# A change to a kernel

A Trainium2 kernel in raw Bass. Each change is traced through the code before it is run; then its result is given, and at the end why.

## The inputs

From the reference program:

~~~python
kernel_name = 'mk_flamingo_gated_d4_seqx_r8_634b9e'
~~~

The reference program's inputs, by name, type and shape:

~~~text
x: float32 [8, 128, 512]
ctx_4096: float32 [8, 128, 512]
pos_BxS2: int32 [8, 128]
mask_BxSxS2_ik0: int32 [8, 128, 128]
g_xattn: float32 [4]
g_ffn: float32 [4]
L0_xattn_Wq: float32 [1536, 512]
L0_xattn_Wk: float32 [384, 512]
L0_xattn_Wv: float32 [384, 512]
L0_xattn_Wo: float32 [512, 1536]
L0_ffn_W_base: float32 [512, 512]
L0_ffn_gate_W: float32 [8, 512]
L0_ffn_A: float32 [8, 8, 512]
L0_ffn_B: float32 [8, 512, 8]
L1_ffn_W_base: float32 [512, 512]
L1_ffn_b_base: float32 [512]
L1_ffn_enc0: float32 [32, 512]
L1_ffn_enc1: float32 [8, 512]
L1_ffn_coefs0: float32 [3, 512, 32]
L1_ffn_coefs1: float32 [3, 512, 8]
L1_ffn_mask0: bool [3, 512, 32]
L1_ffn_mask1: bool [3, 512, 8]
L2_xattn_Wq: float32 [512, 4096]
L2_xattn_Wk: float32 [512, 1024]
L2_xattn_Wv: float32 [512, 1024]
L2_xattn_Wo: float32 [4096, 512]
L2_ffn_W_base: float32 [512, 512]
L2_ffn_b_base: float32 [512]
L2_ffn_W_router: float32 [8, 512]
L2_ffn_lora_A: float32 [8, 16, 512]
L2_ffn_lora_B: float32 [8, 512, 16]
L3_xattn_Wq: float32 [4096, 512]
L3_xattn_Wk: float32 [1024, 512]
L3_xattn_Wv: float32 [1024, 512]
L3_xattn_Wd: float32 [512, 4096]
L3_ffn_W_base: float32 [512, 512]
L3_ffn_b_base: float32 [512]
L3_ffn_W_gate: float32 [8, 512]
L3_ffn_W_thr: float32 [512]
L3_ffn_b_thr: float32 [1]
L3_ffn_A_w: float32 [8, 16, 512]
L3_ffn_B_w: float32 [8, 512, 16]
~~~

## The kernel

This version passes the check below. Parts that the changes do not touch are left out, as marked.

~~~python
from contextlib import ExitStack
import numpy as np
import concourse.bass as bass
from concourse import mybir
from concourse.alu_op_type import AluOpType as ALU
F32 = mybir.dt.float32
F32R = mybir.dt.float32r
I32 = mybir.dt.int32
U8 = mybir.dt.uint8
ACT = mybir.ActivationFunctionType
X_AXIS = mybir.AxisListType.X
B, P, D = 8, 128, 512
T = B * P
C = D // P
HALF = 4
GH = 4
# ... lines 17 to 33 left out
NORM_BANK = {"A0": 6, "F0": 0, "F1": 2, "A2": 2, "F2": 0, "A3": 2, "F3": 0}
NORM_BANKS = {"F1": 1}
# ... lines 36 to 84 left out
    def last_use(self, i, t):
        kind = {0: ("Q", 0), 1: ("K", 1), 2: ("Q", 1), 3: ("W", 1), 4: ("Q", 2)}[t]
        return max(n for n, task in enumerate(self.order) if task[3:5] == kind and task[5] <= i) + 1
    def kinds(self, want, b, pro):
        n = lambda k: sum(1 for kind, _ in self.fill[k] if kind in want)
        if pro:
            return sum(n(k) for k in range(3, b))
        return sum(n(k) for k in range(3, 8)) + sum(n(k) for k in range(b))
    def kinds_group(self, want):
        return sum(1 for f in self.fill.values() for kind, _ in f if kind in want)
    def index(self, want, g, b, k, when=NOW):
        if self.packed:
            return sum(1 for t in self.order[:self.place(g, b, k, when)] if t[3] in want)
        inside = sum(1 for kind, _ in self.fill[b][:k] if kind in want)
        base = self.kinds(want, b, when != NOW) + inside
        return base if when == PROLOGUE else self.kinds_group(want) * g + base
    def tile(self, g, b, k, when=NOW):
        if self.packed:
            n = self.place(g, b, k, when)
            return n, n % 2
        base = self.off[b] + k if when == NOW else self.prologue.index((b, k))
        return (base if when == PROLOGUE else self.per_group * g + base), base % 2
    def bank_user(self, i, b, k, when):
        if not self.packed:
            user = self.two_before(b, k, when)
            if user is None:
                return None
            pb, pk, pw = user
            kind = self.fill[pb][pk][0]
            return kind, self.index("KQ" if kind in "KQ" else kind, i, pb, pk, pw)
        n = self.place(i, b, k, when) - 2
        if n < 0:
            return None
        kind, ahead = self.order[n][3], self.order[:n]
        if kind == "W":
            return kind, sum(1 for t in ahead if t[3] == "W" or t[3] == "K" and t[5] % 2)
        return kind, sum(1 for t in ahead if t[3] in ("KQ" if kind in "KQ" else kind))
    def two_before(self, b, k, when):
        seq = self.prologue if when == PROLOGUE else [(s, j) for s in range(8) for j in range(len(self.fill[s]))]
        n = seq.index((b, k)) - 2
        if n >= 0:
            return seq[n] + (when,)
        if when == PROLOGUE:
            return None
        return self.prologue[n] + (BEFORE,)
    def ready(self, want, g, half):
        if self.packed:
            return sum(1 for t in self.order if t[3] in want and
                       (t[5] < g or t[5] == g and (half == 1 or self.half[t[1]] == 0)))
        if half == 1:
            return g * self.kinds_group(want) + self.kinds(want, 3, False)
        return g * self.kinds_group(want) + self.kinds(want, 7, True)
def build(nc, inp, out):
    ctx = ExitStack()
    with ctx:
        sem = lambda name: ctx.enter_context(nc.semaphore(name))
        cursor = [384]
        def region(size):
            at = cursor[0]
            cursor[0] += (size + 31) // 32 * 32
            return at
        def at(name, shape, dt, offset):
            return nc.alloc_sbuf_tensor_at(name, shape, dt, offset=offset)
        def new(name, shape, dt):
            size = int(np.prod(shape[1:])) * (1 if dt == U8 else 4)
            return at(name, shape, dt, region(size))
        x = new("x", [P, B, D], F32)
# ... lines 152 to 159 stand in the diff
        probs = new("probs", [P, GH * 2 * P], F32)
        ot_hi = new("ot_hi", [P, GH * P], F32R)
        ot_lo = new("ot_lo", [P, GH * P], F32R)
        vt = new("vt", [P, HALF * P], F32)
        xn = new("xn", [P, 2, D], F32)
        bias = new("bias", [P, D], F32)
        consts = new("consts", [P, 2 * P + NE + C], F32)
        ident, blk = consts[:, 0:P], consts[:, P:2 * P]
        iota8, pidx = consts[:, 2 * P:2 * P + NE], consts[:, 2 * P + NE:]
        kc = new("kc", [P, B, 16], F32)
        gates = new("gates", [P, 8], F32)
        tg = new("tg", [P, 8], F32)
        stats = new("stats", [P, SLOTS, 6], F32)
        mv = new("mv", [P, SLOTS, 2], F32)
        ve = new("ve", [P, SLOTS], F32)
        rstd = new("rstd", [P, SLOTS], F32)
        minus_half = new("minus_half", [P, 1], F32)
        negmax = new("negmax", [P, 2, GH], F32)
        nbias = new("nbias", [P, 2, GH], F32)
        st = new("st", [P, GH * P], F32)
        sums = new("sums", [P, 2, GH], F32)
        rsums = new("rsums", [P, 2, GH], F32)
        gt = new("gt", [P, 16, QUAD, NE], F32)
        gl = new("gl", [P, B, NE + 2], F32)
        thr = new("thr", [P, 8], F32)
        bthr = new("bthr", [P, 1], F32)
        assert cursor[0] <= nc.sbuf_usable_end
        Lq = [Layer("L0", 4, 96, 2, False, 0), Layer("L2", 8, 128, 1, True, 4), Layer("L3", 8, 128, 1, True, 6)]
        for L in Lq:
            n, hd, s = L.name, L.hd, L.sources
            kv = B * s * P * 4
            vb = B * s * hd * 4
            at_q, at_o = (r_wo, r_wq) if n == "L2" else (r_wq, r_wo)
            L.wq_hi = at(f"wq_hi{n}", [P, L.chunks, C, P], F32R, at_q)
            L.wq_lo = at(f"wq_lo{n}", [P, L.chunks, C, P], F32R, at_q + 8192)
            L.wkv_hi = at(f"wkv_hi{n}", [P, 2, C, P], F32R, r_wkv)
            L.wkv_lo = at(f"wkv_lo{n}", [P, 2, C, P], F32R, r_wkv + 4096)
            L.wo_hi = at(f"wo_hi{n}", [P, L.chunks, D], F32R, at_o)
            L.wo_lo = at(f"wo_lo{n}", [P, L.chunks, D], F32R, at_o + 8192)
            L.q_hi = at(f"q_hi{n}", [P, GH, T], F32R, r_q)
            L.q_lo = at(f"q_lo{n}", [P, GH, T], F32R, r_q + 16384)
            L.k_hi = at(f"k_hi{n}", [P, B, s, P], F32R, r_k)
            L.k_lo = at(f"k_lo{n}", [P, B, s, P], F32R, r_k + kv)
            L.v_hi = at(f"v_hi{n}", [P, B, s, hd], F32R, r_v)
            L.v_lo = at(f"v_lo{n}", [P, B, s, hd], F32R, r_v + vb)
            L.pt_hi = at(f"pt_hi{n}", [P, s, GH * P], F32R, r_pt)
            L.pt_lo = at(f"pt_lo{n}", [P, s, GH * P], F32R, r_pt + s * 2048)
        vw = {(0, 0): at("vw00", [P, HALF * P], F32, r_wq + 6144), (1, 0): at("vw10", [P, HALF * P], F32, r_wq + 14336),
              (0, 1): xn[:, 1], (1, 1): at("vw11", [P, HALF * P], F32, r_wo + 6144)}
        rope_a = at("rope_a", [P, 2, D], F32, r_pt + 4096)
        rope_b = at("rope_b", [P, D], F32, r_pt + 8192)
        cos2 = at("cos2", [P, T], F32, r_k + 8192)
        sin2 = at("sin2", [P, T], F32, r_k + 12288)
        rot3 = at("rot3", [P, 2, P], F32, r_k + 8192)
        mask2 = at("mask2", [P, B, P], F32, r_v + 8192)
        mask3 = at("mask3", [P, 1, P], F32, r_k + 8192 + 1024)
        mask_in = at("mask_in", [P, B, P], I32, r_v)
        FF = []
        for f, er, extra in ((0, 64, 0), (1, 0, 0), (2, 128, 0), (3, 128, 2)):
            n = er + NE + extra
            at_w = r_wo if f == 2 else r_wq
            at_a = r_wkv if f == 0 else r_k + 9728
            at_hi, at_lo, at_h = (r_q, r_q + 2048, r_q + 4096) if f == 0 else (r_q + 6144, r_q + 10240, r_q + 14336)
            FF.append(dict(
                f=f, er=er, cols=n,
                wt_hi=at(f"wt_hi{f}", [P, C, D], F32R, at_w),
                wt_lo=at(f"wt_lo{f}", [P, C, D], F32R, at_w + 8192),
                ag_hi=at(f"ag_hi{f}", [P, C, n], F32R, at_a) if er else None,
                ag_lo=at(f"ag_lo{f}", [P, C, n], F32R, at_a + 2208) if er else None,
                lb_hi=at(f"lb_hi{f}", [P, D], F32R, at_hi) if er else None,
                lb_lo=at(f"lb_lo{f}", [P, D], F32R, at_lo) if er else None,
                hw=at(f"hw{f}", [P, QUAD, P], F32, at_h) if er else None))
        ct_raw = at("ct_raw", [P, C, T], F32, r_q + 16384)
# ... lines 233 to 239 stand in the diff
        kvs_hi = at("kvs_hi", [P, B, P], F32R, r_q + 26624)
        kvs_lo = at("kvs_lo", [P, B, P], F32R, r_wo + 12288)
        sel = at("sel", [P, B, B * 8], F32R, r_q + 14336)
        spread = at("spread", [B * 8, B, P], F32R, r_q + 6144)
        tab_raw = at("tab_raw", [P, C, 2, P], F32, r_wo)
        tab_hi = at("tab_hi", [P, C, 2, P], F32R, r_wo + 4096)
        tab_lo = at("tab_lo", [P, C, 2, P], F32R, r_wo + 8192)
        pos_i = at("pos_i", [P, T], I32, r_k + 8192)
        pos_f = at("pos_f", [P, T], F32, r_k)
        pos_n = at("pos_n", [P, T], F32, r_k + 4096)
        onehot = [at(f"onehot{c}", [P, T], F32R, place)
                  for c, place in enumerate((r_v + 4096, r_v + 8192, r_k + 8192, r_k + 12288))]
        four = at("four", [P, C, D], F32, r_q + 16384)
        cf_in = at("cf_in", [P, C, 3, 40], F32, r_q + 24576)
        cm_in = at("cm_in", [P, C, 3, 40], I32, r_q + 26496)
        cm_f = at("cm_f", [P, C, 3, 40], F32, r_q + 28416)
        ws = at("ws", [P, C, 40], F32, r_q + 30336)
        enc = at("enc", [40, D], F32, r_q + 10240)
        gk = at("gk", [40, D], F32, r_q + 12288)
        bcs = at("bcs", [P, 2, D], F32, r_q + 16384)
        rec = at("rec", [B * 8, 2, D // 2], F32, r_q + 20480)
        rec_hi = at("rec_hi", [B * 8, 2, D // 2], F32R, r_q + 22528)
        rec_lo = at("rec_lo", [B * 8, 2, D // 2], F32R, r_q + 24576)
        strip = lambda ap, b: ap[:, :, b * P:(b + 1) * P]
        ps = ctx.enter_context(nc.psum_tensor("ps", [P, 8, 512], F32))
        S_BANK, T_BANK, ST_BANK, O_BANK, Y_BANK = 2, 4, 5, 6, 7
        for L in Lq:
            L.s_proj = sem(f"{L.name}_proj")
            L.s_rope = sem(f"{L.name}_rope") if L.rope else None
            L.s_rsum = sem(f"{L.name}_rsum") if L.rope else None
            L.s_qk_head = sem(f"{L.name}_qk_head")
            L.s_qk = sem(f"{L.name}_qk")
            L.s_w = sem(f"{L.name}_w")
            L.s_v_head = sem(f"{L.name}_v_head")
            L.s_v = sem(f"{L.name}_v")
            L.s_s = sem(f"{L.name}_s")
            L.s_kq = sem(f"{L.name}_kq") if L.rope else None
            L.s_st = sem(f"{L.name}_st") if L.rope else None
            L.s_smax = sem(f"{L.name}_smax")
            L.s_nb = None if L.rope else sem(f"{L.name}_nb")
            L.s_e = sem(f"{L.name}_e")
            L.s_rs = sem(f"{L.name}_rs")
            L.s_p = sem(f"{L.name}_p")
            L.s_t = sem(f"{L.name}_t")
            L.s_pt_head = sem(f"{L.name}_pt_head")
            L.s_pt = sem(f"{L.name}_pt")
            L.s_o = sem(f"{L.name}_o")
            L.s_o_head = sem(f"{L.name}_o_head")
            L.s_ot = sem(f"{L.name}_ot")
            L.s_y = sem(f"{L.name}_y")
            L.s_x = sem(f"{L.name}_x")
        raw_in = [sem(f"raw_in{i}") for i in range(RAW)]
        w_head = sem("w_head")
        w_done = sem("w_done")
        x_in = [sem(f"x_in{j}") for j in range(B // 2)]
        ct_in = [sem(f"ct_in{h}") for h in range(2)]
        ct_head, ct_done, ct_rest = sem("ct_head"), sem("ct_done"), sem("ct_rest")
        cst_in, cst, sel_dma, sel_done = sem("cst_in"), sem("cst"), sem("sel_dma"), sem("sel_done")
        g_in, g_tanh = sem("g_in"), sem("g_tanh")
        ln_var, ln_rstd, ln_xn = sem("ln_var"), sem("ln_rstd"), sem("ln_xn")
        ln_sh = sem("ln_sh")
        ln_t, ln_head, ln_done = sem("ln_t"), sem("ln_head"), sem("ln_done")
        chain = sem("chain")
        pchain = sem("pchain")
        f_h, f_ev, f_t, f_y = sem("f_h"), sem("f_ev"), sem("f_t"), sem("f_y")
        f_nmax, f_exp, f_hw = sem("f_nmax"), sem("f_exp"), sem("f_hw")
        f_thead, f_tdone, f_x = sem("f_thead"), sem("f_tdone"), sem("f_x")
# ... lines 307 to 345 left out
        def triple(pe, dst, l_hi, l_lo, r_hi, r_lo, start, stop):
            pe.matmul(dst, l_hi, r_hi, start=start, stop=False)
            pe.matmul(dst, l_hi, r_lo, start=False, stop=False)
            return pe.matmul(dst, l_lo, r_hi, start=False, stop=stop)
        block = ctx.enter_context(nc.Block())
        @block.sync
        def _(sp):
# ... lines 353 to 415 left out
            def context(c, h):
                half = slice(h * HALF * P, (h + 1) * HALF * P)
# ... lines 418 to 459 left out
            sp.dma_start(pos_i[:], inp["pos"].broadcast_to([P, T])).then_inc(pos_in, 16)
# ... lines 461 to 485 left out
        def _(pe):
            def norm_transpose(phase, b):
# ... lines 488 to 497 left out
                for c in range(C):
                    mm = pe.transpose(ps[:, NORM_BANK[phase] + b % NORM_BANKS.get(phase, 2), c * P:(c + 1) * P],
                                      xn[:, b % 2, c * P:(c + 1) * P], ident)
                mm.then_inc(ln_t, 1)
            def attention(L, phase):
                base, hd, after = W_BASE[phase], L.hd, "F" + phase[1]
                def fillers(b, i, when=NOW, only=None):
                    half = L.half[b]
                    tok = slice(half * HALF * P, (half + 1) * HALF * P)
                    ahead = 0 if when == PROLOGUE or b < 3 else 1
                    for k, (kind, n) in enumerate(L.tasks(i, b, when)):
# ... lines 509 to 522 left out
                        if kind == "V":
                            pe.wait_ge(L.s_w, L.index("V", i, b, k, when) + 1)
                            rows = vw[n, half] if L.packed and L.owner(i, b, when) % 2 else vt
                            for j in range(HALF):
                                mm = pe.transpose(ps[:, bank, j * hd:(j + 1) * hd], rows[0:hd, j * P:(j + 1) * P],
                                                  ident[0:hd, 0:hd])
                            mm.then_inc(L.s_proj, 1)
# ... lines 530 to 544 left out
                        src_hi, src_lo = (xt_hi, xt_lo) if kind == "Q" or n == 1 else (ct_hi, ct_lo)
                        w_hi, w_lo = {"Q": (L.wq_hi[:, n], L.wq_lo[:, n]), "K": (L.wkv_hi[:, 0], L.wkv_lo[:, 0]),
                                      "W": (L.wkv_hi[:, 1], L.wkv_lo[:, 1])}[kind]
                        for c in range(C):
                            mm = triple(pe, ps[:, bank, :], w_hi[:, c, :], w_lo[:, c, :],
                                        src_hi[:, c, tok], src_lo[:, c, tok], c == 0, c == C - 1)
                        mm.then_inc(L.s_proj, 1)
                def keys_queries(b, i, ahead=0):
# ... lines 553 to 556 left out
                    tok = slice(b * P, (b + 1) * P)
                    out = ps[:, ST_BANK, :].rearrange("p (h t) -> p h t", h=GH)
                    triple(pe, out, L.k_hi[:, b, 0], L.k_lo[:, b, 0], L.q_hi[:, :, tok], L.q_lo[:, :, tok],
                           True, True).then_inc(L.s_kq, 1)
                def scores(b, i):
                    bank = S_BANK + (b % 2 if L.sources == 1 else 0)
                    pe.wait_ge(L.s_e, B * i + b + 1)
                    if L.rope:
                        pe.wait_ge(L.s_st, B * i + b + 1)
                        for h in range(GH):
                            mm = pe.transpose(ps[:, bank, h * P:(h + 1) * P], st[:, h * P:(h + 1) * P], ident)
                        mm.then_inc(L.s_s, 1)
# ... lines 569 to 571 left out
                    for h in range(GH):
                        at_ = ps[:, bank + h * L.keys // 512, (h * L.keys) % 512:(h * L.keys) % 512 + L.keys]
                        mm = triple(pe, at_, L.q_hi[0:hd, h, b * P:(b + 1) * P], L.q_lo[0:hd, h, b * P:(b + 1) * P],
                                    L.k_hi[0:hd, b].rearrange("p s k -> p (s k)"),
                                    L.k_lo[0:hd, b].rearrange("p s k -> p (s k)"), True, True)
                    mm.then_inc(L.s_s, 1)
                def transposes(b, i):
# ... lines 579 to 581 left out
                    for h in range(GH):
                        for s in range(L.sources):
                            at_ = (h * L.sources + s) * P + (b % 2 * GH * P if L.rope else 0)
                            mm = pe.transpose(ps[:, T_BANK + s, h * P:(h + 1) * P], probs[:, at_:at_ + P], ident)
                    mm.then_inc(L.s_t, 1)
                def heads_out(b, i):
# ... lines 588 to 592 left out
                    for s in range(L.sources):
                        mm = triple(pe, ps[0:hd, O_BANK, :], L.v_hi[:, b, s], L.v_lo[:, b, s],
                                    L.pt_hi[:, s], L.pt_lo[:, s], s == 0, s == L.sources - 1)
                    mm.then_inc(L.s_o, 1)
                def out_proj(b, i):
# ... lines 598 to 603 left out
                    for h in range(L.chunks):
                        mm = triple(pe, ps[:, Y_BANK, :], ot_hi[:, h * P:(h + 1) * P],
                                    ot_lo[:, h * P:(h + 1) * P], L.wo_hi[:, h], L.wo_lo[:, h],
                                    h == 0, h == L.chunks - 1)
                    mm.then_inc(L.s_y, 1)
# ... lines 609 to 810 left out
                def groups():
                    if L.packed:
                        three_groups()
                    else:
                        with pe.Fori(0, L.groups - 1) as i:
                            group(i)
                steps = Steps()
                steps.scores, steps.transposes, steps.heads_out, steps.out_proj = scores, transposes, heads_out, out_proj
                steps.keys_queries, steps.fillers, steps.begin, steps.groups = keys_queries, fillers, begin, groups
                return steps
            def gates(f, b):
                rows, phase, F = slice(b * P, (b + 1) * P), f"F{f}", FF[f]
                pe.wait_ge(ln_done, LNT[phase] + b + 1)
                if b == 0:
                    pe.wait_ge(w_done, W_BASE[phase] + 1)
                if b >= 2:
                    pe.wait_ge(f_ev, FM[f] + b - 1)
                for c in range(C):
                    mm = triple(pe, ps[:, 2 + b % 2, 0:F["cols"]], xt_hi[:, c, rows], xt_lo[:, c, rows],
                                F["ag_hi"][:, c], F["ag_lo"][:, c], c == 0, c == C - 1)
                mm.then_inc(f_h, 1)
            def products(f, b):
                F, base, phase = FF[f], W_BASE[f"F{f}"], f"F{f}"
                rows = slice(b * P, (b + 1) * P)
                pe.wait_ge(ln_done, LNT[phase] + b + 1)
                if b == 0:
                    pe.wait_ge(w_done, base + (C + 1 if F["er"] else C))
                if b >= 4:
                    pe.wait_ge(f_x, FN[f] + b - 3)
                elif f == 0:
                    pe.wait_ge(Lq[0].s_x, B * Lq[0].groups + 1)
                elif f == 1:
                    pe.wait_ge(rot_out, b + 1)
                else:
                    L = Lq[f - 1]
                    pe.wait_ge((L.s_pt, L.s_st, L.s_ot, L.s_x)[b], B * L.groups + (1 if b == 3 else 0))
                for c in range(C):
                    mm = triple(pe, ps[:, 4 + b % 4, :], xt_hi[:, c, rows], xt_lo[:, c, rows],
                                F["wt_hi"][:, c], F["wt_lo"][:, c], c == 0, c == C - 1 and not F["er"])
                if not F["er"]:
                    mm.then_inc(f_y, 1)
            def turn(f, q):
                pe.wait_ge(f_hw, FQ[f] + q + 1)
                pe.wait_ge(ln_done, LNT[f"F{f}"] + 7 + q)
                for j in range(QUAD):
                    mm = pe.transpose(ps[0:FF[f]["er"], q, j * P:(j + 1) * P], FF[f]["hw"][:, j, 0:FF[f]["er"]], ident)
                mm.then_inc(f_t, 1)
            def experts(f, b):
                F, j = FF[f], slice(b % QUAD * P, (b % QUAD + 1) * P)
                er = F["er"]
                if b % QUAD == 0:
                    pe.wait_ge(f_tdone, FQ[f] + b // QUAD + 1)
                if b == 0:
                    pe.wait_ge(w_done, W_BASE[f"F{f}"] + C + 2)
                triple(pe, ps[:, 4 + b % 4, :], ot_hi[0:er, j], ot_lo[0:er, j], F["lb_hi"][0:er],
                       F["lb_lo"][0:er], False, True).then_inc(f_y, 1)
            def key_turn(b):
                pe.wait_ge(k_exp, b + 1)
                if b >= 2:
                    pe.wait_ge(k_done, b - 1)
                for c in range(C):
                    mm = pe.transpose(ps[:, 2 + b % 2, c * P:(c + 1) * P],
                                      probs[:, b % 2 * D + c * P:b % 2 * D + (c + 1) * P], ident)
                mm.then_inc(k_t, 1)
            def key_products(b):
                pe.wait_ge(k_done, b + 1)
# ... lines 877 to 886 stand in the diff
                pe.wait_ge(sel_done, 1)
                if h == 0:
                    pe.wait_ge(f_ev, FM[0] + 7)
                else:
                    pe.wait_ge(we_done, C)
                for k in range(B):
                    b, part = HALF * h + k // 2, slice(k % 2 * 2, k % 2 * 2 + 2)
                    pe.wait_ge(a_done, b + 1)
                    pe.matmul(ps[0:B * 8, bank, 0:D // 2], sel[:, k], strip(xt_hi, b)[:, part], start=k == 0, stop=False)
                    mm = pe.matmul(ps[0:B * 8, bank, 0:D // 2], sel[:, k], strip(xt_lo, b)[:, part], start=False,
                                   stop=k == B - 1)
                mm.then_inc(a_den, 1)
            def spread_out(b):
                h = b // HALF
                pe.wait_ge(sel_done, 2)
                pe.wait_ge(a_rdone, h + 1)
                if b == 0:
                    pe.wait_ge(we_done, 3)
                else:
                    pe.wait_ge(a_copy, b)
                for part in range(2):
                    k, cols = b % HALF * 2 + part, slice(part * D // 2, (part + 1) * D // 2)
                    pe.matmul(ps[:, 1, cols], spread[:, k], rec_hi[:, h], start=True, stop=False)
                    mm = pe.matmul(ps[:, 1, cols], spread[:, k], rec_lo[:, h], start=False, stop=True)
                mm.then_inc(a_bc, 1)
            def numerators(b):
                pe.wait_ge(k_kvdone, 1)
                pe.wait_ge(a_done, b + 1)
                if b == 0:
                    pe.wait_ge(f_ev, FM[0] + B)
                else:
                    pe.wait_ge(a_x, b)
                triple(pe, ps[:, 3, :], kvs_hi[:, b], kvs_lo[:, b], strip(xt_hi, b), strip(xt_lo, b),
                       True, True).then_inc(a_num, 1)
            def rope_table(k):
                t, tok = k // 2, slice(k % 2 * 512, (k % 2 + 1) * 512)
                pe.wait_ge(tab_done, 1)
                pe.wait_ge(oh, C)
                pe.wait_ge(f_x, 5 + k)
                for c in range(C):
                    pe.matmul(ps[:, 4 + k, :], tab_hi[:, c, t], onehot[c][:, tok], start=c == 0, stop=False)
                    mm = pe.matmul(ps[:, 4 + k, :], tab_lo[:, c, t], onehot[c][:, tok], start=False, stop=c == C - 1)
                mm.then_inc(oh_mm, 1)
            def l1_coefficients():
                pe.wait_ge(four_in, 64)
                pe.wait_ge(ws_done, 1)
                pe.wait_ge(f_tdone, 1)
                for c in range(C):
                    mm = pe.matmul(ps[0:40, 0, :], ws[:, c], four[:, c], start=c == 0, stop=c == C - 1)
                mm.then_inc(gk_mm, 1)
            def l1_weight(c):
                pe.wait_ge(gk_done, 1)
                if c == 0:
                    pe.wait_ge(f_tdone, 2)
                elif c >= 2:
                    pe.wait_ge(we_done, c - 1)
                pe.matmul(ps[:, 1 - c % 2, :], enc[:, c * P:(c + 1) * P], gk[:], start=True, stop=True).then_inc(we_mm, 1)
            def middle(a2, a3):
                last = Lq[1].groups - 1
                a2.scores(0, last)
                a2.keys_queries(1, last)
                a2.fillers(0, last, only=0)
                a2.keys_queries(2, last)
                a2.scores(1, last)
                a2.transposes(0, last)
                a2.fillers(0, last, only=1)
# ... lines 953 to 1320 left out
        def _(v):
            links = [0]
            def link(ins):
                links[0] += 1
                ins.then_inc(chain, 1)
                v.wait_ge(chain, links[0])
            def norm_stats(phase, b):
                n = LN[phase] + b
                at_ = b % SLOTS
                link(v.bn_stats(stats[:, at_], x[:, b]))
                link(v.bn_aggr(mv[:, at_], stats[:, at_]))
# ... lines 1332 to 1335 left out
            def norm_rows(phase, b):
# ... lines 1337 to 1341 left out
                v.tensor_scalar(xn[:, b % 2], x[:, b], mv[:, at_, 0:1], rstd[:, at_:at_ + 1],
                                ALU.subtract, ALU.mult).then_inc(ln_xn, 1)
            def norm_shift(phase, b):
                at_ = b % SLOTS
                v.wait_ge(ln_rstd, LN[phase] + b + 1)
                v.tensor_scalar(ve[:, at_:at_ + 1], mv[:, at_, 0:1], rstd[:, at_:at_ + 1], -1.0,
                                ALU.mult, ALU.mult).then_inc(ln_sh, 1)
            def norm_tail(phase, b):
                n = LNT[phase] + b
                v.wait_ge(ln_head, n + 1)
                cols = slice(b * P, (b + 1) * P)
# ... lines 1353 to 1358 left out
            def context_tail(p):
                half, chunks = slice(p // 2 * HALF * P, (p // 2 + 1) * HALF * P), slice(p % 2 * 2, p % 2 * 2 + 2)
                v.wait_ge(ct_head, p + 1)
                v.tensor_tensor(ct_lo[:, chunks, half], ct_raw[:, chunks, half], ct_hi[:, chunks, half],
                                ALU.subtract).then_inc(ct_done, 1)
            def scale_bias(f):
                v.wait_ge(b_in, 16 * (FB[f] + 1))
                v.tensor_scalar(bias[:], bias[:], tg[:, 2 * f + 1:2 * f + 2], None, ALU.mult).then_inc(b_tg, 1)
            def attention(L, phase):
                hd, after = L.hd, "F" + phase[1]
                def evacuate(b, k, i, when=NOW):
                    kind, n = L.tasks(i, b, when)[k]
                    half = L.half[b]
                    batches = slice(half * HALF, (half + 1) * HALF)
# ... lines 1373 to 1382 left out
                    if not L.rope:
# ... lines 1384 to 1389 left out
                        tok = slice(half * HALF * P, (half + 1) * HALF * P)
                        v.tensor_tensor(L.q_lo[0:hd, n, tok], ps[0:hd, bank, :], L.q_hi[0:hd, n, tok], ALU.subtract)
                        part = slice((P - hd) * n, (P - hd) * (n + 1))
                        v.tensor_tensor(L.q_lo[part, GH - 1, tok], ps[hd:P, bank, :], L.q_hi[part, GH - 1, tok],
# ... lines 1394 to 1403 left out
                    if L.name == "L2":
                        tok = slice(half * 512, (half + 1) * 512)
                        cos, sin = view(cos2[:, tok]), view(sin2[:, tok])
                    else:
                        cos, sin = (rot3[:, j:j + 1, :].to_broadcast([P, HALF, P]) for j in range(2))
                    v.tensor_tensor(view(rope_a[:, a]), view(ps[:, bank, :]), cos, ALU.mult)
                    v.tensor_tensor(view(rope_b[0:hp]), view(ps[hp:P, bank, :]), sin[0:hp], ALU.mult)
                    v.tensor_tensor(view(rope_b[hp:P]), view(ps[0:hp, bank, :]), sin[hp:P],
                                    ALU.mult).then_inc(L.s_rope, 1)
                def row_max(b, i):
# ... lines 1414 to 1416 left out
                    v.tensor_reduce(negmax[:, b % 2], sc, X_AXIS, ALU.max, negate=True).then_inc(L.s_smax, 1)
# ... lines 1418 to 1420 left out
                    v.tensor_scalar(nbias[:, b % 2], negmax[:, b % 2], L.scale, None, ALU.mult).then_inc(L.s_nb, 1)
                def masked(b, i, ahead=0):
# ... lines 1423 to 1426 left out
                    v.tensor_tensor(st[:].rearrange("p (h t) -> p h t", h=GH),
                                    ps[:, ST_BANK, :].rearrange("p (h t) -> p h t", h=GH),
                                    m.to_broadcast([P, GH, P]), ALU.add).then_inc(L.s_st, 1)
                def row_sum(b, i):
                    v.wait_ge(L.s_e, B * i + b + 1 + (2 // L.sources))
                    v.reciprocal(rsums[:, b % 2], sums[:, b % 2]).then_inc(L.s_rs, 1)
# ... lines 1433 to 1436 left out
                def ot_tail(b, i):
                    v.wait_ge(L.s_o_head, B * i + b + 1)
                    whole = L.chunks * P
                    ins = v.tensor_tensor(ot_lo[0:hd, 0:whole], ps[0:hd, O_BANK, 0:whole], ot_hi[0:hd, 0:whole],
                                          ALU.subtract)
                    if L.packed:
                        for c in range(L.chunks):
                            part, cols = slice((P - hd) * c, (P - hd) * (c + 1)), slice(c * P, (c + 1) * P)
                            ins = v.tensor_tensor(ot_lo[hd:P, cols], ps[part, O_BANK, whole:], ot_hi[hd:P, cols],
                                                  ALU.subtract)
                    ins.then_inc(L.s_ot, 1)
                def residual(b, i):
                    v.wait_ge(L.s_y, B * i + b + 1)
                    v.scalar_tensor_tensor(out=x[:, b], in0=ps[:, Y_BANK, :], scalar=tg[:, L.gate:L.gate + 1],
                                           in1=x[:, b], op0=ALU.mult, op1=ALU.add).then_inc(L.s_x, 1)
# ... lines 1452 to 1692 left out
            spread8 = lambda col: col.unsqueeze(2).to_broadcast([P, QUAD, NE])
            def logits(f, q):
                v.wait_ge(f_ev, FM[f] + QUAD * (q + 1))
                got = gl[:, q * QUAD:(q + 1) * QUAD, 0:NE]
                link(v.tensor_reduce(gt[:, 1, :, 0], got, X_AXIS, ALU.max))
                v.tensor_tensor(gt[:, 2], got, spread8(gt[:, 1, :, 0]), ALU.subtract).then_inc(f_nmax, 1)
            def top2_gate(f, q, part):
                e, iota = gt[:, 0], iota8.unsqueeze(1).to_broadcast([P, QUAD, NE])
                if part == 0:
                    v.wait_ge(f_exp, FQ[f] + q + 1)
                    link(v.tensor_reduce(gt[:, 1, :, 0], e, X_AXIS, ALU.max))
                    link(v.tensor_tensor(gt[:, 2], e, spread8(gt[:, 1, :, 0]), ALU.is_ge))
                    link(v.tensor_tensor(gt[:, 3], gt[:, 2], iota, ALU.mult))
                    link(v.tensor_reduce(gt[:, 4, :, 0], gt[:, 3], X_AXIS, ALU.max))
                elif part == 1:
                    link(v.tensor_tensor(gt[:, 5], gt[:, 3], spread8(gt[:, 4, :, 0]), ALU.is_equal))
                    link(v.scalar_tensor_tensor(out=gt[:, 6], in0=gt[:, 5], scalar=-2.0, in1=e,
                                                op0=ALU.mult, op1=ALU.add))
                    link(v.tensor_reduce(gt[:, 7, :, 0], gt[:, 6], X_AXIS, ALU.max))
                    link(v.tensor_tensor(gt[:, 8], gt[:, 6], spread8(gt[:, 7, :, 0]), ALU.is_ge))
                elif part == 2:
                    link(v.tensor_tensor(gt[:, 9], gt[:, 8], iota, ALU.mult))
                    link(v.tensor_reduce(gt[:, 10, :, 0], gt[:, 9], X_AXIS, ALU.max))
                    link(v.tensor_tensor(gt[:, 11], gt[:, 9], spread8(gt[:, 10, :, 0]), ALU.is_equal))
                    link(v.tensor_tensor(gt[:, 12], gt[:, 11], gt[:, 5], ALU.add))
                else:
                    link(v.tensor_tensor(gt[:, 13], gt[:, 12], e, ALU.mult))
                    link(v.tensor_reduce(gt[:, 14, :, 0], gt[:, 13], X_AXIS, ALU.add))
                    link(v.reciprocal(gt[:, 14, :, 1], gt[:, 14, :, 0]))
                    link(v.scalar_tensor_tensor(out=gt[:, 15], in0=gt[:, 13], scalar=2.0,
                                                in1=spread8(gt[:, 14, :, 1]), op0=ALU.mult, op1=ALU.mult))
            def threshold_gate(f, q):
                e = gt[:, 0]
                v.wait_ge(f_exp, FQ[f] + q + 1)
                v.tensor_scalar(gt[:, 3, :, 0], gt[:, 14, :, 0], 1.0, None, ALU.add)
                link(v.tensor_reduce(gt[:, 1, :, 0], e, X_AXIS, ALU.add))
                v.reciprocal(gt[:, 4, :, 0], gt[:, 1, :, 0])
                link(v.reciprocal(gt[:, 5, :, 0], gt[:, 3, :, 0]))
                link(v.tensor_scalar(gt[:, 6, :, 0], gt[:, 5, :, 0], 0.125, None, ALU.mult))
                link(v.tensor_tensor(gt[:, 7], e, spread8(gt[:, 4, :, 0]), ALU.mult))
                link(v.tensor_tensor(gt[:, 8], gt[:, 7], spread8(gt[:, 6, :, 0]), ALU.subtract))
                link(v.tensor_scalar(gt[:, 9], gt[:, 8], 0.0, None, ALU.max))
                link(v.tensor_reduce(gt[:, 10, :, 0], gt[:, 9], X_AXIS, ALU.add))
                link(v.scalar_tensor_tensor(out=gt[:, 11, :, 0], in0=gt[:, 10, :, 0], scalar=0.0,
                                            in1=gt[:, 10, :, 0], op0=ALU.is_equal, op1=ALU.add))
                link(v.reciprocal(gt[:, 12, :, 0], gt[:, 11, :, 0]))
                link(v.scalar_tensor_tensor(out=gt[:, 15], in0=gt[:, 9], scalar=2.0, in1=spread8(gt[:, 12, :, 0]),
                                            op0=ALU.mult, op1=ALU.mult))
            def weigh(f, q):
                er = FF[f]["er"]
                if FQ[f] + q >= 1:
                    v.wait_ge(f_t, FQ[f] + q)
                h = probs[:, q * QUAD * P:(q + 1) * QUAD * P].rearrange("p (j t) -> p j t", j=QUAD)
                for j in range(QUAD):
                    wide = gt[:, 15, j].unsqueeze(2).to_broadcast([P, NE, er // NE])
                    ins = v.tensor_tensor(FF[f]["hw"][:, j, 0:er].rearrange("p (e r) -> p e r", e=NE),
                                          h[:, j, 0:er].rearrange("p (e r) -> p e r", e=NE), wide, ALU.mult)
                ins.then_inc(f_hw, 1)
            def residual(f, b):
                v.wait_ge(f_y, FN[f] + b + 1)
                if f >= 1:
                    v.wait_ge(b_x, FB[f] * B + b + 1)
                v.scalar_tensor_tensor(out=x[:, b], in0=ps[:, 4 + b % 4, :], scalar=tg[:, 2 * f + 1:2 * f + 2],
                                       in1=x[:, b], op0=ALU.mult, op1=ALU.add).then_inc(f_x, 1)
            def turned(f, q):
                er = FF[f]["er"]
                v.wait_ge(f_thead, FQ[f] + q + 1)
                v.tensor_tensor(ot_lo[0:er], ps[0:er, q, :], ot_hi[0:er], ALU.subtract).then_inc(f_tdone, 1)
            def next_stats(phase, done, b, first=0):
                v.wait_ge(done, first + b + 1)
                norm_stats(phase, b)
            def key_max(b):
                v.wait_ge(cn_in[b // 4], 64)
                v.tensor_reduce(negmax[:, b % 2, b // 2:b // 2 + 1], cn_raw[:, b], X_AXIS, ALU.max,
                                negate=True).then_inc(k_nmax, 1)
            def key_tail(b):
                v.wait_ge(k_head, b + 1)
                v.tensor_tensor(kt_lo[:, b % 2], ps[:, 2 + b % 2, :].rearrange("p (c k) -> p c k", c=C),
                                kt_hi[:, b % 2], ALU.subtract).then_inc(k_done, 1)
# ... lines 1772 to 1780 stand in the diff
                v.tensor_tensor(strip(xt_lo, b), probs[:, b % 2 * D:(b % 2 + 1) * D].rearrange("p (c t) -> p c t", c=C),
                                strip(xt_hi, b), ALU.subtract).then_inc(a_done, 1)
            def coefficients_half():
                v.wait_ge(gk_mm, 1)
                v.tensor_scalar(gk[:], ps[0:40, 0, :], 0.5, None, ALU.mult).then_inc(gk_done, 1)
            def weight_sum(c):
                s = raw_ready(v, W_BASE["F1"], c, 0, 0)
                v.wait_ge(we_mm, c + 1)
                v.tensor_tensor(raw[:, s, 0:D], ps[:, 1 - c % 2, :], raw[:, s, 0:D], ALU.add).then_inc(we_done, 1)
            def reciprocals(h):
                v.wait_ge(a_den, h + 1)
                v.reciprocal(rec[:, h], ps[0:B * 8, 2 if h == 0 else 0, 0:D // 2]).then_inc(a_rec, 1)
            def reciprocal_tail(h):
                v.wait_ge(a_rhead, h + 1)
                v.tensor_tensor(rec_lo[:, h], rec[:, h], rec_hi[:, h], ALU.subtract).then_inc(a_rdone, 1)
            def numerator_share(b):
                v.wait_ge(a_num, b + 1)
                v.wait_ge(a_copy, b + 1)
                link(v.tensor_tensor(ps[:, 3, :], ps[:, 3, :], bcs[:, b % 2], ALU.mult))
            def attend(b):
                v.scalar_tensor_tensor(out=x[:, b], in0=ps[:, 3, :], scalar=tg[:, 2:3], in1=x[:, b],
                                       op0=ALU.mult, op1=ALU.add).then_inc(a_x, 1)
            def mask_values():
                v.wait_ge(m_in, 16)
                v.tensor_scalar(mask2[:], mask_in[:], 0.0, MASKED, ALU.is_equal, ALU.mult).then_inc(m_done, 1)
            def middle(a2, a3):
                last = Lq[1].groups - 1
                a2.row_max(0, last)
                a2.masked(1, last)
                a2.row_sum(0, last)
                scale_bias(2)
                a2.evacuate(0, 0, last)
                a2.pt_tail(0, last)
                a2.masked(2, last)
                a2.row_max(1, last)
                a2.masked(3, last)
                a2.row_max(2, last)
                a2.row_sum(1, last)
                a2.ot_tail(0, last)
                a2.evacuate(1, 0, last)
                a2.evacuate(1, 1, last)
                a2.row_sum(2, last)
                a2.pt_tail(1, last)
                a2.evacuate(2, 0, last)
                a2.residual(0, last)
                a2.ot_tail(1, last)
                a2.row_max(3, last)
                a2.pt_tail(2, last)
                a2.next_stats(0, last)
                a2.row_sum(3, last)
                a2.residual(1, last)
                a2.masked(4, last)
                norm_rows("F2", 0)
                a2.ot_tail(2, last)
                a2.row_max(4, last)
                a2.pt_tail(3, last)
                a2.next_stats(1, last)
                a2.row_sum(4, last)
                a2.masked(5, last)
                a2.residual(2, last)
                a2.ot_tail(3, last)
                a2.row_max(5, last)
                a2.pt_tail(4, last)
                a2.next_stats(2, last)
                a2.row_sum(5, last)
                a2.masked(6, last)
                a2.residual(3, last)
# ... lines 1848 to 2317 left out
        def _(act):
# ... lines 2319 to 2334 left out
            def gate_weight(f):
                F = FF[f]
# ... lines 2337 to 2349 left out
            def attention(L, phase):
# ... lines 2351 to 2354 left out
                def head(b, k, i, when=NOW):
# ... lines 2356 to 2374 left out
                    elif L.packed:
                        tok = slice(half * HALF * P, (half + 1) * HALF * P)
                        part = slice((P - hd) * n, (P - hd) * (n + 1))
                        act.wait_ge(L.s_proj, t + 1)
                        act.copy(L.q_hi[0:hd, n, tok], ps[0:hd, bank, :])
                        act.copy(L.q_hi[part, GH - 1, tok], ps[hd:P, bank, :]).then_inc(L.s_qk_head, 1)
# ... lines 2381 to 2416 left out
                def o_head(b, i):
# ... lines 2418 to 2422 left out
                    if L.packed:
                        for c in range(L.chunks):
                            part = slice((P - hd) * c, (P - hd) * (c + 1))
# ... lines 2426 to 2670 left out
            def context_head(p):
                half, chunks = slice(p // 2 * HALF * P, (p // 2 + 1) * HALF * P), slice(p % 2 * 2, p % 2 * 2 + 2)
                act.wait_ge(ct_in[p // 2], 64)
                act.copy(ct_hi[:, chunks, half], ct_raw[:, chunks, half]).then_inc(ct_head, 1)
# ... lines 2675 to 2685 left out
            def key_head(b):
# ... lines 2687 to 2689 left out
                act.copy(kt_hi[:, b % 2], ps[:, 2 + b % 2, :].rearrange("p (c k) -> p c k", c=C)
# ... lines 2691 to 3103 left out
        def _(gp):
# ... lines 3105 to 3118 left out
            def gate_weight(f):
                F = FF[f]
                weight_tail(W_BASE[f"F{f}"], 0, 0, 0, F["ag_lo"][:].rearrange("p c n -> p (c n)"),
                            F["ag_hi"][:].rearrange("p c n -> p (c n)"), C * F["cols"])
            def attention(L, phase):
# ... lines 3124 to 3153 left out
                def normalise(b, i):
# ... lines 3155 to 3157 left out
                    gp.tensor_tensor(pv, pv, rsums[:, b % 2].unsqueeze(2).to_broadcast([P, GH, L.keys]),
                                     ALU.mult).then_inc(L.s_p, 1)
# ... lines 3160 to 3281 left out
            def positions(k):
# ... lines 3283 to 3285 left out
                elif k == 1:
                    own(gp.tensor_scalar(pos_n[:], pos_f[:], 0.0, float(C * P), ALU.is_lt, ALU.mult))
# ... lines 3288 to 3297 left out
            def coefficient_product():
                own(gp.tensor_tensor(cf_in[:], cf_in[:], cm_f[:], ALU.mult))
# ... lines 3300 to 3304 left out
            def kvs_rows():
                gp.wait_ge(Lq[0].s_o, B * Lq[0].groups)
                for b in range(B):
                    ins = gp.tensor_tensor(kvs[:, b].rearrange("p (g e) -> p g e", e=16),
                                           kc[:, b:b + 1].to_broadcast([P, P // 16, 16]),
                                           blk.rearrange("p (g e) -> p g e", e=16), ALU.mult)
# ... lines 3311 to 3531 left out
            def context_tail(p):
                half, chunks = slice(p // 2 * HALF * P, (p // 2 + 1) * HALF * P), slice(p % 2 * 2, p % 2 * 2 + 2)
                gp.wait_ge(ct_head, p + 1)
                gp.tensor_tensor(ct_lo[:, chunks, half], ct_raw[:, chunks, half], ct_hi[:, chunks, half],
# ... lines 3536 to 3562 left out
def shape_constants():
# ... lines 3564 to 3576 left out
    rope3 = _np.stack([cos[:P].T, sin[:P].T], 1)
# ... lines 3578 to 3591 left out
def kernel(**inputs):
# ... lines 3593 to 3620 left out
    arr["ctx_t"] = a["ctx_4096"].reshape(T, C, P).transpose(1, 2, 0)
    arr["pos"] = a["pos_BxS2"].reshape(1, T)
# ... lines 3623 to 3625 left out
    arr["L0_proj"] = packed_heads(a["L0_xattn_Wq"].T, 1).reshape(C, P, 4, GH - 1, P).transpose(
        2, 3, 1, 0, 4).reshape(4, GH - 1, P, C * P)
    arr["L0_kv"] = packed_keys_values(a["L0_xattn_Wk"].T.reshape(C, P, 4, 96), a["L0_xattn_Wv"].T.reshape(C, P, 4, 96))
    arr["L0_out"] = packed_heads(a["L0_xattn_Wo"].T, 0).reshape(4, GH - 1, P, D)
    arr["L2_proj"] = proj_tiles(a["L2_xattn_Wq"], a["L2_xattn_Wk"], a["L2_xattn_Wv"], 128, 8)
    arr["L2_out"] = a["L2_xattn_Wo"].reshape(8, GH, 128, D)
    arr["L3_proj"] = proj_tiles(a["L3_xattn_Wq"].T, a["L3_xattn_Wk"].T, a["L3_xattn_Wv"].T, 128, 8)
    arr["L3_out"] = a["L3_xattn_Wd"].T.reshape(8, GH, 128, D)
    for f in range(4):
        arr[f"F{f}_w"] = a[f"L{f}_ffn_W_base"].T.reshape(C, P, D)
# ... lines 3636 to 3639 left out
    for f, (la, lg, lb) in lora.items():
        cols = [a[la].reshape(-1, D).T, a[lg].T]
# ... lines 3642 to 3659 left out
~~~

## The check

Each version is built for the chip and then run in the instruction-level simulator with its race detector on. The run must end, and the outputs must be finite and agree with the reference within bounds. A version can fail by a data race, a semaphore race, a deadlock, NaN or inf, wrong values, a read of memory that it has not written, or a refusal by the build. The simulator fills memory that was never written with NaN and refuses most reads of bytes that still belong to an earlier tile.

## Change 1, to the kernel above

~~~diff
--- before.py
+++ after.py
@@ -152,8 +152,10 @@
         r_xt = region(2 * 16384)
         xt_hi = at("xt_hi", [P, C, T], F32R, r_xt)
         xt_lo = at("xt_lo", [P, C, T], F32R, r_xt + 16384)
-        ct_hi = new("ct_hi", [P, C, T], F32R)
-        ct_lo = new("ct_lo", [P, C, T], F32R)
+        r_ct = region(2 * 16384)
+        ct_hi = at("ct_hi", [P, C, T], F32R, r_ct)
+        ct_lo = at("ct_lo", [P, C, T], F32R, r_ct + 16384)
+        ct_two = at("ct_two", [P, 2, C, T], F32R, r_ct)
         r_wq, r_wkv, r_wo = region(16384), region(8192), region(16384)
         r_q, r_k, r_v, r_pt = region(32768), region(16384), region(12288), region(10240)
         raw = new("raw", [P, RAW, RAW_COLS], F32)
@@ -233,7 +235,7 @@
         cn_raw = at("cn_raw", [P, B, D], F32, r_wo)
         kt_hi = at("kt_hi", [P, 2, C, P], F32R, r_pt)
         kt_lo = at("kt_lo", [P, 2, C, P], F32R, r_pt + 4096)
-        kvm = at("kvm", [P, P], F32, r_pt + 8192)
+        kvm = at("kvm", [P, 2, P], F32, r_pt + 8192)
         kvs = at("kvs", [P, B, P], F32, r_pt)
         sel_in = at("sel_in", [P, B, B * 8], F32, r_pt + 4096)
         spread_in = at("spread_in", [B * 8, B, P], F32, r_pt + 6144)
@@ -877,10 +879,13 @@
                 pe.wait_ge(ct_done if b < HALF else ct_rest, 2)
                 if b >= 2:
                     pe.wait_ge(k_sum, b - 1)
+                both = ps[:, 4 + b % 2, 0:2 * P].rearrange("p (s t) -> p s t", s=2)
+                tok = slice(b * P, (b + 1) * P)
                 for c in range(C):
-                    mm = triple(pe, ps[:, 4 + b % 2, 0:P], kt_hi[:, b % 2, c], kt_lo[:, b % 2, c],
-                                ct_hi[:, c, b * P:(b + 1) * P], ct_lo[:, c, b * P:(b + 1) * P],
-                                c == 0, c == C - 1)
+                    if c < C - 1:
+                        pe.matmul(both, kt_hi[:, b % 2, c], ct_two[:, :, c, tok], start=c == 0, stop=False)
+                    pe.matmul(both[:, 0], kt_lo[:, b % 2, c], ct_hi[:, c, tok], start=False, stop=False)
+                mm = pe.matmul(both, kt_hi[:, b % 2, C - 1], ct_two[:, :, C - 1, tok], start=False, stop=True)
                 mm.then_inc(k_kv, 1)
             def l1_denominators(h):
                 bank = 2 if h == 0 else 0
@@ -1772,9 +1777,10 @@
             def key_sums(b):
                 v.wait_ge(k_kv, b + 1)
                 link(v.reciprocal(rsums[:, 0, 0:1], sums[:, b % 2, b // 2:b // 2 + 1]))
-                link(v.scalar_tensor_tensor(out=kvm[:], in0=ps[:, 4 + b % 2, 0:P], scalar=rsums[:, 0, 0:1],
-                                            in1=blk, op0=ALU.mult, op1=ALU.mult))
-                v.tensor_reduce(kc[:, b], kvm[:].rearrange("p (g e) -> p e g", e=16), X_AXIS,
+                link(v.scalar_tensor_tensor(out=kvm[:], in0=ps[:, 4 + b % 2, 0:2 * P].rearrange("p (s t) -> p s t", s=2),
+                                            scalar=rsums[:, 0, 0:1], in1=blk.unsqueeze(1).to_broadcast([P, 2, P]),
+                                            op0=ALU.mult, op1=ALU.mult))
+                v.tensor_reduce(kc[:, b], kvm[:].rearrange("p s (g e) -> p e (s g)", e=16), X_AXIS,
                                 ALU.add).then_inc(k_sum, 1)
             def e_tail(b):
                 v.wait_ge(a_head, b + 1)
~~~

### Trace

1. The hunks in order.
   - Allocation: `ct_hi` and `ct_lo` come from one `region(2 * 16384)` named `r_ct`. A third name, `ct_two` [P, 2, C, T] F32R, covers both.
   - `kvm` grows from [P, P] to [P, 2, P] at `r_pt + 8192`.
   - `key_products`: the output becomes 256 columns of bank 4 + b%2. The three-matmul `triple` per chunk becomes one wide and one narrow matmul. `k_kv` is still incremented once.
   - `key_sums`: the `scalar_tensor_tensor` works on [P, 2, P], and the reduce folds s as well as g into `kc[:, b]`. `k_sum` is unchanged.

2. Addresses of the context tensors. C*T*4 = 4*1024*4 = 16384 bytes per partition, a multiple of 32. Two `new` calls used to take r and r+16384; the single region gives the same two offsets and leaves the cursor at the same place. No later tensor moves. In `ct_two` the s step is C*T = 4096 elements, 16384 bytes, so `ct_two[:, 0, c, tok]` is `ct_hi[:, c, tok]` and `ct_two[:, 1, c, tok]` is `ct_lo[:, c, tok]`. The step of 4096 fits the 16-bit step field and stays inside the tensor's own row of 8192 elements.

3. Are those bytes written before the first read through the new name? No instruction writes under `ct_two`. ScalarE writes `ct_hi[:, chunks, half]` and increments `ct_head`. `context_tail` on VectorE or GpSimd waits `ct_head >= p + 1`, writes `ct_lo[:, chunks, half]`, and the VectorE one increments `ct_done`. The GpSimd increment is on a line left out. PE waits `pe.wait_ge(ct_done if b < HALF else ct_rest, 2)`. For b = 0, tok is 0:128 in half 0; for b = 3 it is 384:512, still half 0; for b = 4 it is 512:640 and the other semaphore is used; b = 7 ends at 1024. The new matmul reads exactly the hi and lo bytes that the old three read under the same wait. Both writers produce F32R, so the bytes are rounded as F32R whatever name reads them. Whether a builder check looks for a producer by tensor name is not shown in the code, and the Trainium skill does not say; this remains a small risk.

4. Could the strided read touch the other half while it is being written? The pattern is two runs of 128 elements 4096 apart. For b = 0, c = 0 these are elements 0..127 and 4096..4223. Half 1 of chunk 0 is 512..1023 and 4608..5119. The bytes are disjoint. The existing `L.q_hi[:, :, tok]` operand has the same kind of gaps.

5. Shape legality of the wide matmul. The stationary operand `kt_hi[:, b % 2, c]` is [P, 128]. The moving operand is [P, 2, 128], 256 columns, below 512. The output `both` is [P, 2, 128] contiguous in columns 0:256, 1024 bytes, half a bank. `keys_queries` already uses a 3-D output with a 3-D moving operand. `both[:, 0]` is [P, 128] against `ct_hi[:, c, tok]`, also [P, 128].

6. The accumulation run for b = 0, bank 4.
   - c = 0: wide with start=True clears the bank's written bits and writes columns 0:256. Narrow lo*hi adds to 0:128, whose bits are set.
   - c = 1 and c = 2: wide adds, narrow adds.
   - c = 3: the `if` is false, so only the narrow matmul runs. Then the wide one with `C - 1` and stop=True runs and carries `k_kv`.
   
   Totals are four wide and four narrow. Columns 0:128 hold the sum of hi*hi + lo*hi, and columns 128:256 hold hi*lo. The only start in the group is the first matmul, so no later start clears another sum's bits. The Trainium skill's page on PSUM states that a matmul without the first flag adds where the bit is set, and that is the case for every later write. The last-issued matmul carries the increment; the TensorE page states that matmuls complete in program order, so `k_kv` covers the narrow one before it.

7. Do the extra columns 128:256 meet another user of banks 4 and 5? F0 `products` writes 4 + b%4 over all 512 columns, and `transposes` and `keys_queries` also fill their banks, so an order against columns 0:128 of such a whole-bank access orders the rest. For reuse by b = 2, PE waits `k_sum >= 1`, incremented by the reduce of b = 0. That reduce follows the linked PSUM read of bank 4. For b = 7 the wait is 6, from b = 5, the same parity. The ordering of the PE block against the phases before and after is in lines left out, but collisions go by bank, and the bank set is unchanged.

8. `kvm` space. It now occupies `r_pt` + 8192..9216, inside the 10240 bytes. `kt_lo` is 2*4*128*4 = 4096 bytes and ends at 8192, so it touches without overlap. L0's `pt_lo` has s = 2: 4096 + 4096 = 8192, also clear. `spread_in` is 8*128*4 = 4096 bytes at 6144, ending at 10240, so it covers the new 512 bytes. It already covered 8192..8704 on partitions 0 to 63, and one tensor's load must already follow or precede the `kvm` accesses as a whole. A load split in two between 8704 and 9216 would be the only exception; its issuing line is left out. `rope_b` at 8192, 2048 bytes, likewise covered the old `kvm` and belongs to later layers.

9. The vector multiply. in0 is PSUM [P, 2, 128], the only PSUM tensor input. in1 is `blk.unsqueeze(1).to_broadcast([P, 2, P])`, a zero step over s in SBUF. The output is [P, 2, P] in fp32 SBUF. All three are 3-D including partitions, and the `[P, 1]` scalar comes from `rsums`, linked just before. All operands start at partition 0, so no quadrant mismatch arises.

10. Is the regrouping in the reduce expressible? `kvm` is split with e = 16, g = 8: s step 128 count 2, g step 16 count 8, e step 1. After the permutation, (s g) joins because 128 = 8*16, giving step 16, count 16. The input is [P, 16, 16], and the X axis sums 16 values into `kc[:, b]` [P, 16]. Each e receives the masked hi*hi + lo*hi from s = 0 and hi*lo from s = 1, the same mathematical sum as before, with only fp32 rounding order changed. Both halves are multiplied by the same `rsums` and `blk`.

11. Reuse of the single `kvm`. In `key_sums(b)` the multiply is linked, so the reduce reads finished data. In `key_sums(b + 1)` a reciprocal is linked before the next multiply. It sits behind the reduce on VectorE's strict FIFO, and the next operation starts after the pipe empties, so the reduce's reads are over before the next `kvm` write.

12. Weighing. No new race, value change or illegal shape follows from the printed lines. The riskiest new access is PE's read through `ct_two`, which nothing writes by that name; `pe.wait_ge(ct_done if b < HALF else ct_rest, 2)` together with the equal byte offsets closes it. A name-based build check or a split load of `spread_in` remains as residual doubt. The forecast is a pass.

Verdict before the run: it passes the check (chance of passing: 86 in 100).

### Result

The version read memory that it had not written, or went out of bounds.

~~~text
RuntimeError: Attempt to read data for sbuf tensor ct_two_54 (id: 11) accessed memory that's potentially conflicting with
  - ct_hi_52 (line 147, 
~~~

## Trying a fix

The simulator refuses a read through `ct_two_54` (id 11) because bytes it covers belong to `ct_hi_52`. Line 147 belongs to the latter and counts out as `return nc.alloc_sbuf_tensor_at(...)` in `at`. The message is cut there, so any further owner is missing. `context_head` writes through `ct_hi`, `context_tail` through `ct_lo`; nothing writes through `ct_two`. The wide matmul in `key_products` then reads `ct_two[:, :, c, tok]`, made a third allocation by the change. Step 3 proved equal addresses and a sufficient wait, but treated the name as a small risk; ownership follows the allocation. The repair must supply one allocation for writers and readers. Making `ct_hi` and `ct_lo` views of `ct_two` does so and keeps the wide read. No other printed new access has this slip: `kvm` is written and read under one name.

~~~diff
--- before.py
+++ after.py
@@ -154,7 +154,6 @@
         xt_lo = at("xt_lo", [P, C, T], F32R, r_xt + 16384)
         r_ct = region(2 * 16384)
-        ct_hi = at("ct_hi", [P, C, T], F32R, r_ct)
-        ct_lo = at("ct_lo", [P, C, T], F32R, r_ct + 16384)
         ct_two = at("ct_two", [P, 2, C, T], F32R, r_ct)
+        ct_hi, ct_lo = ct_two[:, 0], ct_two[:, 1]
         r_wq, r_wkv, r_wo = region(16384), region(8192), region(16384)
         r_q, r_k, r_v, r_pt = region(32768), region(16384), region(12288), region(10240)
~~~

Every write and read of the context halves now goes through one allocation, so the wide read finds its own bytes. Addresses and space stay the same, and slicing a view is already done with `ident` and `vw`. A left-out line that needs a tensor handle, or a race detector that takes the strided read as one solid range, could still fail. The stretched `kvm` and the mixed-width accumulation have not yet been exercised. A pass is likely. Chance of passing: 84 in 100.

The patched version passed the check.

The run confirms that one allocation lets the wide read through, and that the stretched `kvm` and the mixed-width accumulation agree with the reference; it was not run on a chip. The patch only quiets the check: offsets, instructions and waits are those of the failing version. It gives up no overlap and no part of the change. No other printed place needs mending. The try credits step 3 with too much: the equal addresses are counted in step 2, and the `ct_rest` wait rests on a GpSimd increment in a left-out line.

## Why change 1 failed

The deciding rule is the check's own, printed above the diff: most reads of bytes that still belong to an earlier tile are refused, here the wide matmul's. Before the change, `triple` read through `ct_hi` and `ct_lo`, the tensors that had been written. By the code, a chip would read the same bytes in the failing version behind the same `ct_done`/`ct_rest` wait.

The trace in hindsight. Step 3 went wrong. It stated "No instruction writes under `ct_two`" and then left a check by name as "a small risk", treating equal bytes and a semaphore wait as enough. Step 12 repeated this: "together with the equal byte offsets closes it". The check's printed rule goes by the tensor that owns the bytes, and three `at(...)` calls on `r_ct` make three tensors, so the refusal was certain on any schedule.

The printed kernel showed the contrast: `rope_a` and `mask2` also overlay other regions, but are written by their own name, and slices such as `L.wq_hi[:, n]` stay within one tensor.

Step 11 also leaned on the pipe emptying between operations, which is too broad: the Trainium skill's page on VectorE says that an instruction that is not held can start earlier. What closes the step is the link that it also names: in `key_sums(b + 1)` the multiply waits for its reciprocal, which stands behind the reduce in the strict FIFO. The counts in steps 2, 6, 8 and 10 hold.

To carry over. When a change adds another `at(...)` tensor over bytes that existing tensors fill, check that each read goes through the tensor that last wrote the bytes; for most reads equal offsets and a correct wait do not satisfy this simulator, while slices of one allocation do.
